# Macaron transformer layer: top-1 expert FFN, rotary attention, expert FFN

A Trainium2 kernel in raw Bass, and a series of changes to it. Each change is traced through the code, then its result is given.

The kernel runs an expert FFN, a rotary attention block and a second expert FFN over 16 sequences held in SBUF as 32 row tiles of `X`. In each FFN, `norm_stats` and `normalise` fill `XN`, `route` picks one expert per row and a place for it, rows are scattered to DRAM by expert, and 48 grouped tiles pass through a pipeline of Tensor, Scalar and Vector slots. Results are gathered back and added to `X` by `add_back`, and `bn_stats` measures each finished row for the next normalisation. Attention runs batch by batch with heads in flight on all engines, using fixed PSUM banks for scores, transposes and sums. Every engine is one in-order program, and counted semaphores order all accesses across engines; `norm_stats` raises a variance count on Vector and waits for the square root that Scalar's `act_sqrt` returns.

## The inputs

The reference program's inputs, by name, type and shape:

~~~text
L0_attn_x: float32 [16, 256, 128]
L0_attn_Wq: float32 [128, 1024]
L0_attn_Wk: float32 [128, 1024]
L0_attn_Wv: float32 [128, 1024]
L0_attn_Wo: float32 [1024, 128]
L0_ffn_Wr: float32 [128, 8]
L0_ffn_br: float32 [8]
L0_ffn_W1: float32 [8, 128, 512]
L0_ffn_b1: float32 [8, 512]
L0_ffn_W2: float32 [8, 512, 128]
L0_ffn_b2: float32 [8, 128]
~~~

## The kernel

This version passes the check below. Parts that the changes do not touch are left out, as marked.

~~~python
from contextlib import ExitStack
import concourse.bass as bass
from concourse import mybir
F32 = mybir.dt.float32
F32R = mybir.dt.float32r
I32 = mybir.dt.int32
U32 = mybir.dt.uint32
ALU = mybir.AluOpType
ACT = mybir.ActivationFunctionType
AX = mybir.AxisListType
P = 128
BATCH, SEQ, D = 16, 256, 128
HEADS, HEAD = 16, 64
EXPERTS, DFF = 8, 512
TILES = BATCH * SEQ // P
QT = SEQ // P
PARTS = 2
PT = TILES // PARTS
NGP = PT + EXPERTS
NG = PARTS * NGP
FC = DFF // P
HALF = HEADS // 2
PAIRS = HALF // 2
EPS = 1e-5
ROW = 4
RING = 4
C_ID, C_LOW, C_ONE = 0, P, 2 * P
C_ROPE = 3 * P
C_DESC = C_ROPE + 4 * QT * HEAD
C_THR = C_DESC + EXPERTS
C_TIX = C_THR + PT
C_ALL = C_TIX + NGP
# ... lines 33 to 59 left out
def macaron_kernel(nc, x, wq, wk, wv, wo, wr, br, w1, b1, w2, b2, consts, out):
    x_t = x.rearrange("b (n p) d -> p (b n) d", p=P)
    out_t = out.rearrange("b (n p) d -> p (b n) d", p=P)
    grouped_x = [nc.dram_tensor(f"grouped_x{k}", [NGP * P, D], F32).ap() for k in range(PARTS)]
    grouped_y = [nc.dram_tensor(f"grouped_y{k}", [NGP * P, D], F32).ap() for k in range(PARTS)]
    with ExitStack() as ctx:
        def sb(name, shape, dt=F32):
            return ctx.enter_context(nc.sbuf_tensor(name, shape, dt))
        def sem(name):
            return ctx.enter_context(nc.semaphore(name))
        bank = [ctx.enter_context(nc.psum_tensor(f"bank{n}", [P, 512], F32)) for n in range(8)]
        con = sb("con", [P, C_ALL])
        X = sb("X", [P, TILES, D])
        XN = sb("XN", [P, TILES, D])
# ... lines 74 to 90 left out
        XNT = sb("XNT", [P, 2, ROW * P])
        R = sb("R", [P, 8, TILES * EXPERTS])
# ... lines 93 to 98 left out
        XG = sb("XG", [P, RING, D])
# ... lines 100 to 103 left out
        HT = shared[:, 2 * DFF:4 * DFF].rearrange("p (r c t) -> p r c t", r=2, c=FC)
        Y = sb("Y", [P, RING, D])
# ... lines 106 to 114 left out
        V = sb("V", [P, 2, QT, 512])
# ... lines 116 to 118 left out
        E = sb("E", [P, 4, QT, SEQ])
        W1_raw = (E[:, :, :, :].rearrange("p r t s -> p (r t s)"), V[:, :, :, :].rearrange("p h t s -> p (h t s)"))
        W1_HALF = EXPERTS * DFF // 2
        ET = sb("ET", [P, 2, QT * SEQ])
        OT = shared[:, :].rearrange("p (j s) -> p j s", j=HEADS // 2)
        ident = con[:, C_ID:C_ID + P]
        lower = con[:, C_LOW:C_LOW + P]
        ones_sq = con[:, C_ONE:C_ONE + P]
        def table(kind, which, tt):
            at = C_ROPE + ((2 * kind + which) * QT + tt) * HEAD
            return con[:, at:at + HEAD]
# ... lines 130 to 210 left out
        LOGIT_BANK, X_BANK = 6, (0, 7)
# ... lines 212 to 237 left out
        def ffn_tensor(pe, s, n):
# ... lines 239 to 259 left out
            def expert(r):
                return pe.snap(experts[r % RING], min_val=0, max_val=EXPERTS - 1)
            def slot(q, r, w1=True, th=True, tx=True, w2=True, ahead=True):
                j, p = q * RING + r, r % 2
                if w1:
                    e = expert(r)
                    pe.wait_ge(s.xt_lo_out, j + 1)
                    if not (isinstance(j, int) and j < 2):
                        pe.wait_ge(s.h_out, j - 1)
                    for a, (xs, ws) in enumerate(((XT_hi, W1_hi), (XT_hi, W1_lo), (XT_lo, W1_hi))):
                        mm = pe.matmul(bank[1 + p][:, :], xs[:, p, :], ws[:, bass.ds(e * DFF, DFF)],
                                       start=(a == 0), stop=(a == 2))
                    mm.then_inc(s.h_mm, 1)
                    if ahead:
                        load_expert(q, r + 1)
                if th:
                    pe.wait_ge(s.h_out, j)
                    if not (isinstance(j, int) and j < 3):
                        pe.wait_ge(s.ht_out, j - 2)
                    for c in range(FC):
                        mm = pe.transpose(bank[3 + (1 - p)][:, c * P:(c + 1) * P],
                                          Hs[:, 1 - p, c * P:(c + 1) * P], ident)
                    mm.then_inc(s.ht_mm, 1)
                if tx:
                    turn_x(j + 2, (r + 2) % RING, q + (r + 2) // RING)
                if w2:
                    e2 = expert(r - 2)
                    pe.wait_ge(s.ht_out, j - 1)
                    if not (isinstance(j, int) and j < 4):
                        pe.wait_ge(s.y_out, j - 3)
                    for c in range(FC):
                        mm = pe.matmul(bank[5 + p][:, 0:D], HT[:, p, c, :],
                                       W2[:, bass.ds(e2 * (FC * D) + c * D, D)],
                                       start=(c == 0), stop=(c == FC - 1))
                    mm.then_inc(s.y_mm, 1)
            pe.wait_ge(s.routed, PARTS)
            pe.wait_ge(w1_lo_set, 2 * (n + 1))
            if n == 0:
# ... lines 298 to 310 left out
        def turn_rows(pe, s, g):
            pe.wait_ge(s.normed, ROW * (g + 1))
            if g >= 2:
                pe.wait_ge(s.turned_out, g - 1)
            for k in range(ROW):
                mm = pe.transpose(bank[g % 2][:, k * P:(k + 1) * P], XN[:, g * ROW + k, :], ident)
            mm.then_inc(s.turned, 1)
        def rank(pe, s, part):
            pe.wait_ge(s.onehot, part + 1)
            cols = slice(part * PT * EXPERTS, (part + 1) * PT * EXPERTS)
            pe.matmul(bank[3][:, cols], lower, R[:, 3, cols], start=True, stop=True)
            pe.matmul(bank[4][:, cols], ones_sq, R[:, 3, cols], start=True, stop=True).then_inc(s.ranked, 1)
        def logits(pe, s, g):
            pe.wait_ge(s.turned_out, g + 1)
            for k in range(ROW):
                t = g * ROW + k
                mm = pe.matmul(bank[LOGIT_BANK][:, t * EXPERTS:(t + 1) * EXPERTS], XNT[:, g % 2, k * P:(k + 1) * P],
                               Wr[:, :], start=True, stop=True)
            mm.then_inc(s.logits, 1)
        def of_part(part):
            return slice(part * PT, (part + 1) * PT)
        def act_sqrt(act, sl, var_ready, count, sqrt_ready):
            act.wait_ge(var_ready, count)
            act.activation(ln[:, 1, sl], ln[:, 0, sl], ACT.Sqrt).then_inc(sqrt_ready, 1)
        def turned_out(act, s, g):
            act.wait_ge(s.turned, g + 1)
            if g >= 2:
                act.wait_ge(s.logits, g - 1)
            act.activation(XNT[:, g % 2, :], bank[g % 2][:, :], ACT.Copy).then_inc(s.turned_out, 1)
        def ffn_scalar(act, s, n):
            for part in range(PARTS):
                if part == 1 or n == 0:
                    act_sqrt(act, of_part(part), s.var_ready, part + 1, s.sqrt_ready)
                    for g in range(part * PT // ROW, (part + 1) * PT // ROW):
                        turned_out(act, s, g)
                if part == 0 and n == 0:
                    act.wait_ge(w1_in, 16 * 2)
                    for k in range(2):
                        act.activation(W1_hi[:, k * W1_HALF:(k + 1) * W1_HALF], W1_raw[k], ACT.Copy
                                       ).then_inc(w1_hi_set, 1)
                cols = slice(part * PT * EXPERTS, (part + 1) * PT * EXPERTS)
                act.wait_ge(s.shifted, part + 1)
                act.activation(R[:, 4, cols], R[:, 1, cols], ACT.Exp).then_inc(s.exped, 1)
            def copy_x(j, p):
                act.wait_ge(s.xt_mm, j + 1)
                if not (isinstance(j, int) and j < 2):
                    act.wait_ge(s.h_mm, j - 1)
                act.activation(XT_hi[:, p, :], bank[X_BANK[p]][:, 0:P], ACT.Copy).then_inc(s.xt_hi_out, 1)
            def slot(j, p, xt=True):
                act.wait_ge(s.h_mm, j + 1)
                if not (isinstance(j, int) and j < 2):
                    act.wait_ge(s.ht_mm, j - 1)
                act.activation(Hs[:, p, :], bank[1 + p][:, :], ACT.Copy).then_inc(s.h_out, 1)
                if xt:
                    copy_x(j + 2, p)
            copy_x(0, 0)
            copy_x(1, 1)
            slot(0, 0)
            slot(1, 1)
            with act.Fori(1, NG // 2 - 1) as q:
                for p in range(2):
                    slot(q * 2 + p, p)
            slot(NG - 2, 0, xt=False)
            slot(NG - 1, 1, xt=False)
        def norm_stats(dve, sl, s_var, s_sqrt, count):
            link(dve, dve.tensor_scalar(ln[:, 0, sl], mv[:, sl, 1], EPS, None, ALU.add))
            dve.drain().then_inc(s_var, 1)
            dve.wait_ge(s_sqrt, count)
            link(dve, dve.reciprocal(ln[:, 2, sl], ln[:, 1, sl]))
            link(dve, dve.tensor_tensor(ln[:, 3, sl], ln[:, 0, sl], ln[:, 2, sl], ALU.mult))
            link(dve, dve.tensor_tensor(ln[:, 4, sl], ln[:, 1, sl], ln[:, 3, sl], ALU.add))
            link(dve, dve.tensor_scalar(ln[:, 3, sl], ln[:, 4, sl], 0.5, None, ALU.mult))
            link(dve, dve.reciprocal(rstd[:, sl], ln[:, 3, sl]))
        def row_stats(dve, part):
# ... lines 385 to 388 left out
            link(dve, ins)
        def aggregate(dve, tiles):
            for t in tiles:
                ins = dve.bn_aggr(mv[:, t, :], stats[:, t, :])
            link(dve, ins)
        def normalise(dve, s, tiles):
            for t in tiles:
                dve.tensor_scalar(XN[:, t, :], X[:, t, :], mv[:, t, 0:1], rstd[:, t:t + 1],
                                  ALU.subtract, ALU.mult).then_inc(s.normed, 1)
        def split_w1(dve, n):
            dve.wait_ge(w1_in, 16 * 2 * (n + 1))
            dve.wait_ge(w1_hi_set, 2)
            for k in range(2):
                cols = slice(k * W1_HALF, (k + 1) * W1_HALF)
                dve.tensor_tensor(W1_lo[:, cols], W1_raw[k], W1_hi[:, cols].bitcast(F32), ALU.subtract
                                  ).then_inc(w1_lo_set, 1)
        def ffn_vector(dve, s, n):
            if n == 0:
                for part in range(PARTS):
                    row_stats(dve, part)
                    if part == 1:
                        route(dve, s, n, 0)
                    aggregate(dve, range(part * PT, (part + 1) * PT))
                    norm_stats(dve, of_part(part), s.var_ready, s.sqrt_ready, part + 1)
                    normalise(dve, s, range(part * PT, (part + 1) * PT))
                split_w1(dve, n)
                route(dve, s, n, 1)
            else:
                dve.wait_ge(wo_added, BATCH)
                for t in range(TILES - QT, TILES):
                    ins = dve.bn_stats(stats[:, t, :], X[:, t, :])
                link(dve, ins)
                aggregate(dve, range(TILES - QT, TILES))
                norm_stats(dve, of_part(1), s.var_ready, s.sqrt_ready, 2)
                normalise(dve, s, range(PT, TILES))
                split_w1(dve, n)
                route(dve, s, n, 1)
            multiply(dve, s, n)
        def route(dve, s, n, part):
            if n == 0 and part == 0:
                dve.wait_ge(b1_turned, 1)
                dve.tensor_copy(b1_col[:, :], bank[5][:, 0:EXPERTS * FC]).then_inc(b1_set, 1)
                dve.wait_ge(b1_set, 1)
                dve.wait_ge(con_in, 16)
                dve.wait_ge(small_in, 16 * 4)
            def te(ap):
                return ap.rearrange("p (t e) -> p t e", e=EXPERTS)
            def et(ap):
                return ap.rearrange("p (e t) -> p e t", t=PT)
            def by_tile(v):
                return v.unsqueeze(2).to_broadcast([P, PT, EXPERTS])
            full = [P, PT, EXPERTS]
            desc = con[:, C_DESC:C_DESC + EXPERTS].unsqueeze(1).to_broadcast(full)
            sl = of_part(part)
            cols = slice(part * PT * EXPERTS, (part + 1) * PT * EXPERTS)
            lg, sh, cand, oh, ex, cnt, inc, exc = (R[:, k, cols] for k in range(8))
            mx, cm, se = (small[:, k, sl] for k in range(3))
            n_of, n_tiles, upto, before, adj = (small[:, k, part * PT:part * PT + EXPERTS] for k in range(3, 8))
            place_f, gate = small[:, 8, sl], small[:, 9, sl]
            dve.wait_ge(s.logits, (part + 1) * PT // ROW)
            link(dve, dve.tensor_tensor(te(lg), te(bank[LOGIT_BANK][:, cols]),
                                        br_all[:, :].unsqueeze(1).to_broadcast(full), ALU.add))
            link(dve, dve.tensor_reduce(mx, te(lg), AX.X, ALU.max))
            dve.tensor_tensor(te(sh), te(lg), by_tile(mx), ALU.subtract).then_inc(s.shifted, 1)
            link(dve, dve.tensor_tensor(te(cand), te(lg), by_tile(mx), ALU.is_equal))
            link(dve, dve.tensor_tensor(te(cand), te(cand), desc, ALU.mult))
            link(dve, dve.tensor_reduce(cm, te(cand), AX.X, ALU.max))
            dve.tensor_tensor(te(oh), te(cand), by_tile(cm), ALU.is_equal).then_inc(s.onehot, 1)
            dve.wait_ge(s.ranked, part + 1)
            link(dve, dve.tensor_copy(et(cnt), te(bank[4][:, cols]).rearrange("p t e -> p e t")))
            dve.wait_ge(const_set, 2)
            link(dve, dve.tensor_tensor_scan(inc, ones[:, :], cnt, 0.0, ALU.mult, ALU.add))
            link(dve, dve.tensor_tensor(exc, inc, cnt, ALU.subtract))
            link(dve, dve.tensor_reduce(n_of, et(cnt), AX.X, ALU.add))
            thr = con[:, C_THR:C_THR + PT].unsqueeze(1).to_broadcast([P, EXPERTS, PT])
            link(dve, dve.tensor_tensor(et(cand), n_of.unsqueeze(2).to_broadcast([P, EXPERTS, PT]), thr, ALU.is_gt))
            link(dve, dve.tensor_reduce(n_tiles, et(cand), AX.X, ALU.add))
            link(dve, dve.tensor_tensor_scan(upto, ones[:, 0:EXPERTS], n_tiles, 0.0, ALU.mult, ALU.add))
            link(dve, dve.tensor_tensor(before, upto, n_tiles, ALU.subtract))
            link(dve, dve.scalar_tensor_tensor(out=adj, in0=before, scalar=float(P), in1=et(exc)[:, :, 0],
                                               op0=ALU.mult, op1=ALU.subtract))
            link(dve, dve.tensor_tensor(et(inc), et(exc), adj.unsqueeze(2).to_broadcast([P, EXPERTS, PT]), ALU.add))
            link(dve, dve.tensor_tensor(te(cand), te(bank[3][:, cols]),
                                        et(inc).rearrange("p e t -> p t e"), ALU.add))
            link(dve, dve.tensor_tensor(cand, cand, oh, ALU.mult))
            link(dve, dve.tensor_reduce(place_f, te(cand), AX.X, ALU.add))
            dve.tensor_copy(place[:, sl], place_f).then_inc(s.placed, 1)
            tiles = slice(part * NGP, (part + 1) * NGP)
            le = [P, NGP, EXPERTS - 1]
            link(dve, dve.tensor_tensor(first_le[:, part, :, :], upto[:, 0:EXPERTS - 1].unsqueeze(1).to_broadcast(le),
                                        con[:, C_TIX:C_TIX + NGP].unsqueeze(2).to_broadcast(le), ALU.is_le))
            link(dve, dve.tensor_reduce(expert_f[:, tiles], first_le[:, part, :, :], AX.X, ALU.add))
            dve.tensor_copy(expert_of[:, tiles], expert_f[:, tiles]).then_inc(s.routed, 1)
            dve.wait_ge(s.exped, part + 1)
            link(dve, dve.tensor_reduce(se, te(ex), AX.X, ALU.add))
            link(dve, dve.reciprocal(gate, se))
            link(dve, dve.tensor_scalar(half_gate[:, sl], gate, 0.5, None, ALU.mult))
        def add_back(dve, s, t):
            row = slice(t, t + 1) if isinstance(t, int) else bass.ds(t, 1)
            dve.scalar_tensor_tensor(out=X[:, row, :].squeeze(1), in0=XN[:, row, :].squeeze(1),
                                     scalar=half_gate[:, row], in1=X[:, row, :].squeeze(1),
                                     op0=ALU.mult, op1=ALU.add).then_inc(s.added, 1)
        def multiply(dve, s, n):
            dve.wait_ge(s.routed, PARTS)
            experts = [dve.alloc_register(f"dve_f{n}_expert{r}") for r in range(RING)]
            def load_expert(q, r):
# ... lines 495 to 497 left out
            def relu(q, r, ahead=True):
                j, p = q * RING + r, r % 2
                e = expert(r)
                dve.wait_ge(s.ht_mm, j + 1)
                if not (isinstance(j, int) and j < 2):
                    dve.wait_ge(s.y_mm, j - 1)
                for c in range(FC):
                    ins = dve.tensor_scalar(HT[:, p, c, :], bank[3 + p][:, c * P:(c + 1) * P],
                                            b1_col[:, bass.ds(e * FC + c, 1)], 0.0, ALU.add, ALU.max)
                ins.then_inc(s.ht_out, 1)
                if ahead:
                    load_expert(q, r + 1)
            def x_lo(j, r):
                dve.wait_ge(s.xt_hi_out, j + 1)
                if not (isinstance(j, int) and j < 2):
                    dve.wait_ge(s.h_mm, j - 1)
                dve.tensor_tensor(XT_lo[:, r % 2, :], bank[X_BANK[r % 2]][:, 0:P], XT_hi[:, r % 2, :].bitcast(F32),
                                  ALU.subtract).then_inc(s.xt_lo_out, 1)
            def add_b2(j, r, stores):
                e = expert(r)
                dve.wait_ge(s.y_mm, j + 1)
                if stores is not None:
                    dve.wait_ge(s.y_stored[r], stores * 16)
                dve.tensor_tensor(Y[:, r, :], bank[5 + r % 2][:, 0:D], b2_all[:, bass.ds(e * D, D)],
                                  ALU.add).then_inc(s.y_out, 1)
# ... lines 523 to 525 left out
            for j in range(RING):
                relu(0, j)
                x_lo(j + 3, j + 3)
                if j >= 1:
                    add_b2(j - 1, j - 1, None)
            last = NG // RING - 1
            back = NG // RING - PT // RING
            def turn(q, groups, end=False):
                for r in range(RING):
                    relu(q, r, ahead=not (end and r == RING - 1))
                    if not end or r + 3 < RING:
                        x_lo(q * RING + (r + 3), r + 3)
                    add_b2(q * RING + (r - 1), (r - 1) % RING, q if r else q - 1)
                    if groups:
                        t = (q - back) * RING + r
                        add_back(dve, s, t)
                        if n == 0:
                            dve.wait_ge(s.added, t + 1)
                            dve.bn_stats(stats[:, bass.ds(t, 1), :].squeeze(1),
                                         X[:, bass.ds(t, 1), :].squeeze(1)).then_inc(s.measured, 1)
            for first, end, groups in ((1, back, ()), (back, back + PT // RING // 2, (0, 1)),
                                       (back + PT // RING // 2, last, (2, 3))):
                for g in groups:
                    dve.wait_ge(s.gathered[g], 16 * ROW)
                with dve.Fori(first, end) as q:
                    turn(q, groups)
            turn(last, True, end=True)
            add_b2(NG - 1, RING - 1, NG // RING - 1)
        def ffn_gpsimd(pool, s, n):
            for part in range(PARTS):
                pool.wait_ge(s.placed, part + 1)
                if n == 0 and part == 0:
                    pool.wait_ge(zero_fill, 16 * PARTS)
                for t in range(part * PT, (part + 1) * PT):
                    pool.indirect_dma_start(out=grouped_x[part], out_offset=bass.IndirectOffsetOnAxis(ap=place[:, t:t + 1], axis=0),
                                            in_=XN[:, t, :], in_offset=None).then_inc(s.scattered[part], 16)
            if n == 0:
                pool.wait_ge(attn_w_in, 16 * 7)
                pool.tensor_copy(w_hi[:, :, :], w_raw[:, :, :]).then_inc(w_hi_set, 1)
                pool.wait_ge(w_hi_set, 1)
                pool.tensor_tensor(w_lo[:, :, :], w_raw[:, :, :], w_hi[:, :, :].bitcast(F32),
                                   ALU.subtract).then_inc(w_lo_set, 1)
            results_stored(pool, s, 0)
            for t in range(PT):
                gather(pool, s, t)
            if n == 1:
                results_stored(pool, s, 1)
                for t in range(PT, TILES):
                    gather(pool, s, t)
        def results_stored(pool, s, part):
            for r in range(RING):
                pool.wait_ge(s.y_stored[r], 16 * (part + 1) * (NGP // RING))
            pool.wait_ge(s.scattered[part], 16 * PT)
        def gather(pool, s, t):
            pool.indirect_dma_start(out=XN[:, t, :], out_offset=None, in_=grouped_y[t // PT],
                                    in_offset=bass.IndirectOffsetOnAxis(ap=place[:, t:t + 1], axis=0)
                                    ).then_inc(s.gathered[t // ROW], 16)
        WO_BANK, LAST_WO_BANK, TX_BANK = 6, 7, 0
        ACT_PROBS = (0, 8, 10)
        REST_AT = 1 + PT // 4
        V_AT = ((4, 5), (6, 7))
        PROB_LAG, TURN_LAG, PV_LAG = 2, 3, 4
        def behind(b, h, lag):
            return (b - 1, h - lag + HEADS) if h < lag else (b, h - lag)
        def pe_turn_x(pe, b, first=False):
            pe.wait_ge(xn_set, b + 1)
            if not first:
                pe.wait_ge(v_set, 4 * b - 1)
            for t in range(QT):
                mm = pe.transpose(bank[TX_BANK][:, t * P:(t + 1) * P], xn[:, t, :], ident)
            mm.then_inc(xT_mm, 1)
        def pe_project(pe, tau, half, m):
            kind, t = m // QT, m % QT
            bk = m % 2
            n = tau if isinstance(tau, int) else tau[0]
            if m == 0:
                pe.wait_ge(xT_lo_set, (tau - half) // 2 + 1 if isinstance(tau, int) else tau[1] + 1)
                if half == 1:
                    pe.wait_ge(v_set, 2 * n - 1)
            elif m == 1:
                if not (isinstance(n, int) and n == 0):
                    pe.wait_ge(v_set, 2 * n)
            else:
                pe.wait_ge(rope_w, 4 * n + m - 1)
            for a, (xs, ws) in enumerate(((xT_hi, w_hi), (xT_hi, w_lo), (xT_lo, w_hi))):
                mm = pe.matmul(bank[bk][:, :], xs[:, t * P:(t + 1) * P], ws[:, 2 * kind + half, :],
                               start=(a == 0), stop=(a == 2))
            mm.then_inc(proj_mm, 1)
        def pe_turn_qk(pe, n, half, j, wo_before=None):
            if j == 0:
                pe.wait_ge(rot_set, 4 * n + 4)
            if not (isinstance(n, int) and n == 0 and j == 0):
                pe.wait_ge(qk_lo_set, 4 * n + j)
            if wo_before is not None:
                pe.wait_ge(wo_added, wo_before)
            for kind in range(2):
                for t in range(QT):
                    mm = pe.transpose(bank[6][:, (kind * QT + t) * P:(kind * QT + t + 1) * P],
                                      rot[:, kind, t, j * P:(j + 1) * P], ident)
            mm.then_inc(turn_mm, 1)
        def pe_scores(pe, b, h, first=False):
            half, i = h // HALF, h % HALF
            j, at = i // 2, HEAD * (i % 2)
            if i % 2 == 0:
                pe.wait_ge(qk_lo_set, 8 * b + 4 * half + j + 1)
            if not first:
                pe.wait_ge(exp_set, HEADS * b + h - 1)
            q = [a[at:at + HEAD, half, j, 0, :] for a in (qk_hi, qk_lo)]
            k = [a[at:at + HEAD, half, j, 1, :] for a in (qk_hi, qk_lo)]
            for t in range(QT):
                for a, (x1, x2) in enumerate(((0, 0), (0, 1), (1, 0))):
                    mm = pe.matmul(bank[2 + h % 2][:, t * SEQ:(t + 1) * SEQ], q[x1][:, t * P:(t + 1) * P], k[x2],
                                   start=(a == 0), stop=(a == 2))
            mm.then_inc(score_mm, 1)
        def pe_turn_e(pe, b, h, first=False):
            if h in ACT_PROBS:
# ... lines 642 to 647 left out
            for kt in range(QT):
                for t in range(QT):
                    mm = pe.transpose(bank[4 + h % 2][:, kt * SEQ + t * P:kt * SEQ + (t + 1) * P],
                                      E[:, h % 4, t, kt * P:(kt + 1) * P], ident)
            mm.then_inc(et_mm, 1)
        def pe_pv(pe, b, h, first=False):
            half, i = h % HEADS // HALF, h % HALF
# ... lines 655 to 660 left out
            for kt in range(QT):
                mm = pe.matmul(bank[7][at:at + HEAD, 0:SEQ], V[:, half, kt, i * HEAD:(i + 1) * HEAD],
                               ET[:, h % 2, kt * SEQ:(kt + 1) * SEQ], start=(kt == 0), stop=(kt == QT - 1))
            mm.then_inc(pv_mm, 1)
        def pe_wo(pe, b, b_prev, last=False):
            pe.wait_ge(ot_set, 8 * (b_prev + 1))
            if not last:
                pe.wait_ge(qk_lo_set, 8 * b + 4)
            for t in range(QT):
                for j in range(HEADS // 2):
                    mm = pe.matmul(bank[LAST_WO_BANK if last else WO_BANK][:, t * D:(t + 1) * D], OT[:, j, t * P:(t + 1) * P], Wo[:, j, :],
                                   start=(j == 0), stop=(j == HEADS // 2 - 1))
            mm.then_inc(wo_mm, 1)
        def pe_batch(pe, b, first=False, last=False):
            for half in range(2):
# ... lines 676 to 679 left out
                for i in range(HALF):
# ... lines 681 to 701 left out
                            logits(pe, ffn[1], g - 1)
                    if prep and i >= 5:
                        pe_turn_qk(pe, tau, tgt, i - 5, wo_before=b if i == 5 and half == 0 and not first else None)
        def attention_tensor(pe):
            pe.wait_ge(w_lo_set, 1)
            pe_turn_x(pe, 0, first=True)
            for m in range(6):
                pe_project(pe, 0, 0, m)
            for j in range(PAIRS - 1):
                pe_turn_qk(pe, 0, 0, j)
            pe_batch(pe, 0, first=True)
            with pe.Fori(1, BATCH - 1) as b:
                pe_batch(pe, b)
            pe_batch(pe, BATCH - 1, last=True)
            for h in range(HEADS, HEADS + PV_LAG):
                if h - TURN_LAG < HEADS:
                    pe_turn_e(pe, BATCH - 1, h - TURN_LAG)
                pe_pv(pe, BATCH - 1, h - PV_LAG)
                if h == HEADS:
                    logits(pe, ffn[1], PT // ROW - 1)
            rank(pe, ffn[1], 0)
            pe_wo(pe, BATCH, BATCH - 1, last=True)
        def act_hi(act, n, half, j):
            act.wait_ge(turn_mm, 4 * n + j + 1)
            act.activation(qk_hi[:, half, j, :, :], bank[6][:, :].rearrange("p (k s) -> p k s", k=2),
                           ACT.Copy).then_inc(qk_hi_set, 1)
        def act_v(act, n, half, t):
            act.wait_ge(proj_mm, 6 * n + 5 + t)
            act.activation(V[:, half, t, :], bank[t % 2][:, :], ACT.Copy).then_inc(v_set, 1)
        def act_x_hi(act, b):
            act.wait_ge(xT_mm, b + 1)
            act.activation(xT_hi[:, :], bank[TX_BANK][:, 0:SEQ], ACT.Copy).then_inc(xT_hi_set, 1)
        def act_ot(act, b, j, first=False):
            act.wait_ge(pv_mm, HEADS * b + 2 * j + 2)
            if not first:
                act.wait_ge(wo_mm, b)
            act.activation(OT[:, j, :], bank[7][:, 0:SEQ], ACT.Copy).then_inc(ot_set, 1)
        def act_et(act, b, h, first=False):
            act.wait_ge(et_mm, HEADS * b + h + 1)
            if not first:
                act.wait_ge(pv_mm, HEADS * b + h - 1)
            act.activation(ET[:, h % 2, :], bank[4 + h % 2][:, :], ACT.Copy).then_inc(et_set, 1)
        def act_exp(act, b, h, first=False):
            act.wait_ge(max_set, HEADS * b + h + 1)
# ... lines 746 to 756 left out
        def act_batch(act, b, first=False, last=False):
            for half in range(2):
                prep = not (last and half == 1)
                tau = 2 * b + half + 1
                tgt = 1 - half
                for i in range(HALF):
                    h = HALF * half + i
                    if last and half == 1 and i > HALF - PT // ROW:
                        turned_out(act, ffn[1], i - (HALF - PT // ROW) - 1)
                    if i == 0 or i == 3:
                        act_hi(act, 2 * b + half, half, 2 if i == 0 else 3)
                    if prep and i >= 6:
                        act_hi(act, tau, tgt, i - 6)
                    if h % 2 == 0 and not (first and h < PV_LAG + 2):
                        eb, eh = behind(b, h, PV_LAG + 2)
                        act_ot(act, eb, eh // 2, first=first)
                    if not (first and h < 1):
                        act_exp(act, *behind(b, h, 1), first=first and h < 5)
                    if not (first and h < TURN_LAG):
                        act_et(act, *behind(b, h, TURN_LAG), first=first and h - TURN_LAG < 2)
                    if (h - PROB_LAG) % HEADS in ACT_PROBS and not (first and h < PROB_LAG):
                        act_prob(act, *behind(b, h, PROB_LAG))
                    if prep and i in V_AT[half]:
                        act_v(act, tau, tgt, V_AT[half].index(i))
                    if half == 0 and i == 6 and not last:
                        act_x_hi(act, b + 1)
                    if last and half == 1 and i == 1:
                        act_sqrt(act, of_part(0), ffn[1].var_ready, 1, ffn[1].sqrt_ready)
        def attention_scalar(act):
            act_sqrt(act, of_part(0), ln2_var, 1, ln2_sqrt)
            act_x_hi(act, 0)
            for t in range(QT):
                act_v(act, 0, 0, t)
            for j in range(PAIRS - 2):
                act_hi(act, 0, 0, j)
            act_batch(act, 0, first=True)
            with act.Fori(1, REST_AT) as b:
                act_batch(act, b)
            act_sqrt(act, of_part(1), ln2_var, 2, ln2_sqrt)
            act.activation(ln[:, 4, 0:1], ones[:, 0:1], ACT.Exp)
            with act.Fori(REST_AT, BATCH - 1) as b:
                act_batch(act, b)
            act_batch(act, BATCH - 1, last=True)
            for h in range(HEADS, HEADS + PV_LAG + 1):
                if h == HEADS:
                    turned_out(act, ffn[1], PT // ROW - 1)
                    act_exp(act, BATCH - 1, HEADS - 1)
                if h % 2 == 0:
                    act_ot(act, BATCH - 1, (h - PV_LAG - 2) // 2)
                if h - TURN_LAG < HEADS:
                    act_et(act, BATCH - 1, h - TURN_LAG)
        def dve_xn(dve, b, first=False):
            if not first:
                dve.wait_ge(xT_mm, b)
            for t in range(QT):
                tile = b * QT + t
                ins = dve.tensor_scalar(xn[:, t, :], X[:, bass.ds(tile, 1), :].squeeze(1) if not isinstance(b, int) else X[:, tile, :],
                                        mv[:, bass.ds(tile, 1), 0:1].squeeze(1), rstd[:, bass.ds(tile, 1)],
                                        ALU.subtract, ALU.mult)
            ins.then_inc(xn_set, 1)
        def dve_x_lo(dve, b):
            dve.wait_ge(xT_hi_set, b + 1)
            dve.tensor_tensor(xT_lo[:, :], bank[TX_BANK][:, 0:SEQ], xT_hi[:, :].bitcast(F32),
                              ALU.subtract).then_inc(xT_lo_set, 1)
        def dve_rope(dve, n, half, m, first=False):
            kind, t = m // QT, m % QT
            dve.wait_ge(proj_mm, 6 * n + m + 1)
            if not (first and m < 2):
                dve.wait_ge(rot_set, 4 * n + m - 1)
            src = bank[m % 2][:, :]
            pb = m % 2
            dve.tensor_tensor(rot_u[:, pb, :].rearrange("p (h d) -> p h d", d=HEAD),
                              src.rearrange("p (h d) -> p h d", d=HEAD),
                              table(kind, 0, t).unsqueeze(1).to_broadcast([P, HALF, HEAD]), ALU.mult)
            dve.tensor_tensor(rot_w[:, pb, :].rearrange("p (h j d) -> p h j d", j=2, h=HALF)[:, :, ::-1, :],
                              src.rearrange("p (h j d) -> p h j d", j=2, h=HALF),
                              table(kind, 1, t).rearrange("p (j d) -> p j d", j=2).unsqueeze(1)
                              .to_broadcast([P, HALF, 2, HEAD // 2]), ALU.mult).then_inc(rope_w, 1)
        def dve_lo(dve, n, half, j):
            dve.wait_ge(qk_hi_set, 4 * n + j + 1)
            dve.tensor_tensor(qk_lo[:, half, j, :, :], bank[6][:, :].rearrange("p (k s) -> p k s", k=2),
                              qk_hi[:, half, j, :, :].bitcast(F32), ALU.subtract).then_inc(qk_lo_set, 1)
        def dve_max(dve, b, h):
            dve.wait_ge(score_mm, HEADS * b + h + 1)
            dve.tensor_reduce(negmax[:, h % 2, :], bank[2 + h % 2][:, :].rearrange("p (t s) -> p t s", t=QT),
                              AX.X, ALU.max, negate=True).then_inc(max_set, 1)
        def dve_prob(dve, b, h):
            dve.wait_ge(exp_set, HEADS * b + h + 1)
            dve.reciprocal(recip[:, h % 2, :], total[:, h % 2, :]).then_inc(recip_set, 1)
            if h in ACT_PROBS:
                return
            dve.wait_ge(recip_set, HEADS * b + h + 1)
            for t in range(QT):
                ins = dve.tensor_scalar(E[:, h % 4, t, :], E[:, h % 4, t, :], recip[:, h % 2, t:t + 1], None, ALU.mult)
            ins.then_inc(prob_set, 1)
        def dve_wo(dve, b, last=False):
            dve.wait_ge(wo_mm, b + 1)
            xs = X[:, bass.ds(b * QT, QT), :]
            dve.tensor_tensor(xs, bank[LAST_WO_BANK if last else WO_BANK][:, 0:QT * D].rearrange("p (t d) -> p t d", t=QT), xs,
                              ALU.add).then_inc(wo_added, 1)
        def dve_measure(dve, b):
            dve.wait_ge(wo_added, b + 1)
            for t in range(QT):
                row = bass.ds(b * QT + t, 1)
                dve.bn_stats(stats[:, row, :].squeeze(1), X[:, row, :].squeeze(1)).then_inc(ffn[1].measured, 1)
        def dve_batch(dve, b, first=False, last=False, rest=False):
            for half in range(2):
                prep = not (last and half == 1)
                tau = 2 * b + half + 1
                tgt = 1 - half
                for i in range(HALF):
                    h = HALF * half + i
                    if i == 0 or (i == 4 and half == 0):
                        dve_lo(dve, 2 * b + half, half, 2 if i == 0 else 3)
                    if prep and i >= 6:
                        dve_lo(dve, tau, tgt, i - 6)
                    if not (first and h < PROB_LAG):
                        dve_prob(dve, *behind(b, h, PROB_LAG))
                    if i == 4 and half == 1:
                        dve_lo(dve, 2 * b + half, half, 3)
                    dve_max(dve, b, h)
                    if half == 0 and i == 5 and not first:
                        dve_wo(dve, b - 1)
                    if half == 0 and i == 4 and not last:
                        dve_xn(dve, b + 1)
                    if prep and i < 4:
                        dve_rope(dve, tau, tgt, i)
                    if half == 0 and i == 6 and not last:
                        dve_x_lo(dve, b + 1)
                    if half == 0 and i == 7 and not first:
                        dve_measure(dve, b - 1)
                    if last and half == 1 and i == 1:
                        dve.wait_ge(ffn[1].measured, PT)
                        aggregate(dve, range(PT))
                        norm_stats(dve, of_part(0), ffn[1].var_ready, ffn[1].sqrt_ready, 1)
                    if last and half == 1 and i == 2:
                        dve.wait_ge(turn_mm, 4 * 2 * BATCH)
                    if last and half == 1 and 2 <= i < 2 + PT // ROW:
                        normalise(dve, ffn[1], range((i - 2) * ROW, (i - 1) * ROW))
                    if half == 1 and i >= 4 and rest:
                        t = PT + (b - 1) * 4 + (i - 4)
                        add_back(dve, ffn[0], t)
                        dve.wait_ge(ffn[0].added, t + 1)
                        dve.bn_stats(stats[:, bass.ds(t, 1), :].squeeze(1),
                                     X[:, bass.ds(t, 1), :].squeeze(1)).then_inc(ffn[0].measured, 1)
        def attention_vector(dve):
            dve.wait_ge(ffn[0].measured, PT)
            aggregate(dve, range(PT))
            norm_stats(dve, of_part(0), ln2_var, ln2_sqrt, 1)
            dve_xn(dve, 0, first=True)
            dve_x_lo(dve, 0)
            for m in range(4):
                dve_rope(dve, 0, 0, m, first=True)
            for j in range(PAIRS - 2):
                dve_lo(dve, 0, 0, j)
            dve_batch(dve, 0, first=True)
            for g in range(PT // ROW, TILES // ROW):
                dve.wait_ge(ffn[0].gathered[g], 16 * ROW)
            with dve.Fori(1, REST_AT) as b:
                dve_batch(dve, b, rest=True)
            dve.wait_ge(ffn[0].measured, TILES)
            aggregate(dve, range(PT, TILES))
            norm_stats(dve, of_part(1), ln2_var, ln2_sqrt, 2)
            with dve.Fori(REST_AT, BATCH - 1) as b:
                dve_batch(dve, b)
            dve_batch(dve, BATCH - 1, last=True)
            for h in range(HEADS - PROB_LAG, HEADS):
                dve_prob(dve, BATCH - 1, h)
            dve.wait_ge(ffn[1].measured, TILES - QT)
            route(dve, ffn[1], 1, 0)
            aggregate(dve, range(PT, TILES - QT))
            dve_wo(dve, BATCH - 1, last=True)
            dve.wait_ge(wo_added, BATCH)
        def pool_rot(pool, n, m):
            pool.wait_ge(rope_w, 4 * n + m + 1)
            if m == 0 and not (isinstance(n, int) and n == 0):
                pool.wait_ge(turn_mm, 4 * n)
            pool.tensor_tensor(rot[:, m // QT, m % QT, :], rot_u[:, m % 2, :], rot_w[:, m % 2, :],
# ... lines 935 to 948 left out
        def load_w1(sp):
            for k in range(2):
                sp.dma_start(W1_raw[k].rearrange("p (e f) -> p e f", e=EXPERTS // 2),
                             w1[k * EXPERTS // 2:(k + 1) * EXPERTS // 2].rearrange("e p f -> p e f")).then_inc(w1_in, 16)
        @block.sync
        def _(sp):
# ... lines 955 to 977 left out
            for g in range(TILES // ROW):
                sp.wait_ge(ffn[1].added, ROW * (g + 1))
                sp.dma_start(out_t[:, ROW * g:ROW * g + ROW, :], X[:, ROW * g:ROW * g + ROW, :]).then_inc(out_done, 16)
            sp.wait_ge(out_done, 16 * (TILES // ROW))
        @block.tensor
        def _(pe):
# ... lines 984 to 1010 left out
def kernel(L0_attn_x, L0_attn_Wq, L0_attn_Wk, L0_attn_Wv, L0_attn_Wo, L0_ffn_Wr, L0_ffn_br, L0_ffn_W1, L0_ffn_b1,
# ... lines 1012 to 1023 left out
    args = [nc.dram_tensor(name, a.shape, mybir.dt.from_np(a.dtype), kind="ExternalInput").ap()
            for name, a in arrays.items()]
    out = nc.dram_tensor("out_0", (BATCH, SEQ, D), F32, kind="ExternalOutput").ap()
# ... lines 1027 to 1030 left out
~~~

## The check

Each version is built for the chip and then run in the instruction-level simulator with its race detector on. The run must end, and the outputs must be finite and agree with the reference within bounds. A version can fail by a data race (a PSUM bank conflict among them), a semaphore race, a deadlock, NaN or inf, wrong values, a read of memory that it has not written, or a refusal by the build. The simulator fills memory that was never written with NaN and refuses most reads of bytes that still belong to an earlier tile.

## Change 1, to the kernel above

~~~diff
--- before.py
+++ after.py
@@ -367,9 +367,13 @@
             copy_x(1, 1)
             slot(0, 0)
             slot(1, 1)
-            with act.Fori(1, NG // 2 - 1) as q:
+            with act.Fori(1, NG // 2 - 2) as q:
                 for p in range(2):
                     slot(q * 2 + p, p)
+            slot(NG - 4, 0)
+            if n == 0:
+                act_sqrt(act, slice(0, PT - RING), ln2_var, 1, ln2_sqrt)
+            slot(NG - 3, 1)
             slot(NG - 2, 0, xt=False)
             slot(NG - 1, 1, xt=False)
         def norm_stats(dve, sl, s_var, s_sqrt, count):
@@ -535,10 +539,11 @@
                     relu(q, r, ahead=not (end and r == RING - 1))
                     if not end or r + 3 < RING:
                         x_lo(q * RING + (r + 3), r + 3)
+                    t = (q - back) * RING + r
+                    if groups:
+                        add_back(dve, s, t)
                     add_b2(q * RING + (r - 1), (r - 1) % RING, q if r else q - 1)
                     if groups:
-                        t = (q - back) * RING + r
-                        add_back(dve, s, t)
                         if n == 0:
                             dve.wait_ge(s.added, t + 1)
                             dve.bn_stats(stats[:, bass.ds(t, 1), :].squeeze(1),
@@ -549,6 +554,10 @@
                     dve.wait_ge(s.gathered[g], 16 * ROW)
                 with dve.Fori(first, end) as q:
                     turn(q, groups)
+            if n == 0:
+                dve.wait_ge(s.measured, PT - RING)
+                aggregate(dve, range(PT - RING))
+                norm_stats(dve, slice(0, PT - RING), ln2_var, ln2_sqrt, 1)
             turn(last, True, end=True)
             add_b2(NG - 1, RING - 1, NG // RING - 1)
         def ffn_gpsimd(pool, s, n):
@@ -783,7 +792,6 @@
                     if last and half == 1 and i == 1:
                         act_sqrt(act, of_part(0), ffn[1].var_ready, 1, ffn[1].sqrt_ready)
         def attention_scalar(act):
-            act_sqrt(act, of_part(0), ln2_var, 1, ln2_sqrt)
             act_x_hi(act, 0)
             for t in range(QT):
                 act_v(act, 0, 0, t)
@@ -792,7 +800,7 @@
             act_batch(act, 0, first=True)
             with act.Fori(1, REST_AT) as b:
                 act_batch(act, b)
-            act_sqrt(act, of_part(1), ln2_var, 2, ln2_sqrt)
+            act_sqrt(act, slice(PT - RING, TILES), ln2_var, 2, ln2_sqrt)
             act.activation(ln[:, 4, 0:1], ones[:, 0:1], ACT.Exp)
             with act.Fori(REST_AT, BATCH - 1) as b:
                 act_batch(act, b)
@@ -915,8 +923,8 @@
             with dve.Fori(1, REST_AT) as b:
                 dve_batch(dve, b, rest=True)
             dve.wait_ge(ffn[0].measured, TILES)
-            aggregate(dve, range(PT, TILES))
-            norm_stats(dve, of_part(1), ln2_var, ln2_sqrt, 2)
+            aggregate(dve, range(PT - RING, TILES))
+            norm_stats(dve, slice(PT - RING, TILES), ln2_var, ln2_sqrt, 2)
             with dve.Fori(REST_AT, BATCH - 1) as b:
                 dve_batch(dve, b)
             dve_batch(dve, BATCH - 1, last=True)
~~~

The change computes `ln2` statistics for the first `PT - RING` tiles inside `multiply`, moves the first `ln2` `act_sqrt` between two late slots, and widens the later statistics. Two things are to be checked: whether each `norm_stats` call on `ln2_var`, including the first one in `attention_vector`, has its own matching `act_sqrt`, and whether `slot(NG - 4, 0)` completes without Vector work from `turn(last, True, end=True)`.

Vector calls `norm_stats` on `ln2_var` three times: `slice(0, PT - RING)` with count 1, `of_part(0)` in `attention_vector` with count 1, and `slice(PT - RING, TILES)` with count 2. Scalar has two calls, waiting for 1 and 2. The `of_part(0)` call raises `ln2_var` to 2 and passes its own wait on the root left from `multiply`. Scalar's second `act_sqrt` may therefore read `ln[:, 0, sl]`, columns 12 to 31, as soon as its loop to `REST_AT` ends. The third `norm_stats` opens with `dve.tensor_scalar(ln[:, 0, sl], mv[:, sl, 1], EPS, None, ALU.add)` on the same columns. Vector's waits on Scalar before it, `qk_hi_set`, `exp_set` and `xT_hi_set`, name only Scalar work queued ahead of that root. Write and read of `ln` are unordered: a data race.

`slot(NG - 4, 0)` is j = 44. Its product needs `xt_lo_out` >= 45, from `x_lo` in turn q = 10, and Vector's `x_lo` at j = 46, in that turn too, already waits for the slot's `copy_x(46, 0)`. The last turn is queued behind, so this place holds.

Verdict: it fails with a data race.

Result: the version failed with a data race.

~~~text
RaceCondition: Single-core race (core 0)
WRITE(ln) without proper synchronization with prior op READ(ln) which is Activation instruction #484, but this WRITE is only synchronized with Activation instructions through #479.
Prior Instruction I-4227 : ACT Activation wait:S[ln2_var]>=2 out=[dt.float32@ln_set+44:[[192, 128], [1, 20]]] in=[dt.float32@ln_set+12:[[192, 128], [1, 20]], 0, 1, 0] func=ActivationFunctionType.Sqrt  update:S[ln2_sqrt]++1
Current Instruction I-6873 : DVE TensorScalarPtr wait:S[dve_step]>=77 out=[dt.float32@ln_set+12:[[192, 128], [1, 20]]] in=[dt.float32@mv_set+25:[[64, 128], [2, 20]], 0.00001] op0=AluOpType.add reverse0=False op1=AluOpType.bypass reverse1=False apply_transpose=False is_tensor_scalar_addr=False is_scalar_tensor_tensor=False is_tensor_tensor_scan=False negate_second_output=False  update:S[dve_step]++1
~~~

## Change 2, to the kernel above

~~~diff
--- before.py
+++ after.py
@@ -367,9 +367,13 @@
             copy_x(1, 1)
             slot(0, 0)
             slot(1, 1)
-            with act.Fori(1, NG // 2 - 1) as q:
+            with act.Fori(1, NG // 2 - 2) as q:
                 for p in range(2):
                     slot(q * 2 + p, p)
+            slot(NG - 4, 0)
+            if n == 0:
+                act_sqrt(act, slice(0, PT - RING), ln2_var, 1, ln2_sqrt)
+            slot(NG - 3, 1)
             slot(NG - 2, 0, xt=False)
             slot(NG - 1, 1, xt=False)
         def norm_stats(dve, sl, s_var, s_sqrt, count):
@@ -535,10 +539,11 @@
                     relu(q, r, ahead=not (end and r == RING - 1))
                     if not end or r + 3 < RING:
                         x_lo(q * RING + (r + 3), r + 3)
+                    t = (q - back) * RING + r
+                    if groups:
+                        add_back(dve, s, t)
                     add_b2(q * RING + (r - 1), (r - 1) % RING, q if r else q - 1)
                     if groups:
-                        t = (q - back) * RING + r
-                        add_back(dve, s, t)
                         if n == 0:
                             dve.wait_ge(s.added, t + 1)
                             dve.bn_stats(stats[:, bass.ds(t, 1), :].squeeze(1),
@@ -549,6 +554,10 @@
                     dve.wait_ge(s.gathered[g], 16 * ROW)
                 with dve.Fori(first, end) as q:
                     turn(q, groups)
+            if n == 0:
+                dve.wait_ge(s.measured, PT - RING)
+                aggregate(dve, range(PT - RING))
+                norm_stats(dve, slice(0, PT - RING), ln2_var, ln2_sqrt, 1)
             turn(last, True, end=True)
             add_b2(NG - 1, RING - 1, NG // RING - 1)
         def ffn_gpsimd(pool, s, n):
@@ -783,7 +792,6 @@
                     if last and half == 1 and i == 1:
                         act_sqrt(act, of_part(0), ffn[1].var_ready, 1, ffn[1].sqrt_ready)
         def attention_scalar(act):
-            act_sqrt(act, of_part(0), ln2_var, 1, ln2_sqrt)
             act_x_hi(act, 0)
             for t in range(QT):
                 act_v(act, 0, 0, t)
@@ -792,7 +800,7 @@
             act_batch(act, 0, first=True)
             with act.Fori(1, REST_AT) as b:
                 act_batch(act, b)
-            act_sqrt(act, of_part(1), ln2_var, 2, ln2_sqrt)
+            act_sqrt(act, slice(PT - RING, TILES), ln2_var, 2, ln2_sqrt)
             act.activation(ln[:, 4, 0:1], ones[:, 0:1], ACT.Exp)
             with act.Fori(REST_AT, BATCH - 1) as b:
                 act_batch(act, b)
@@ -900,9 +908,6 @@
                         dve.bn_stats(stats[:, bass.ds(t, 1), :].squeeze(1),
                                      X[:, bass.ds(t, 1), :].squeeze(1)).then_inc(ffn[0].measured, 1)
         def attention_vector(dve):
-            dve.wait_ge(ffn[0].measured, PT)
-            aggregate(dve, range(PT))
-            norm_stats(dve, of_part(0), ln2_var, ln2_sqrt, 1)
             dve_xn(dve, 0, first=True)
             dve_x_lo(dve, 0)
             for m in range(4):
@@ -915,8 +920,8 @@
             with dve.Fori(1, REST_AT) as b:
                 dve_batch(dve, b, rest=True)
             dve.wait_ge(ffn[0].measured, TILES)
-            aggregate(dve, range(PT, TILES))
-            norm_stats(dve, of_part(1), ln2_var, ln2_sqrt, 2)
+            aggregate(dve, range(PT - RING, TILES))
+            norm_stats(dve, slice(PT - RING, TILES), ln2_var, ln2_sqrt, 2)
             with dve.Fori(REST_AT, BATCH - 1) as b:
                 dve_batch(dve, b)
             dve_batch(dve, BATCH - 1, last=True)
~~~

The change moves the first `ln2` statistics from the start of attention into the end of the first FFN, covers `PT - RING` tiles there, and leaves the rest to the later call. Two things are to be checked: whether `slot(NG - 4, 0)` completes without Vector work from `turn(last, True, end=True)`, and whether every `dve_xn` before the second `norm_stats` reads only `rstd` tiles below `PT - RING`.

Scalar's `slot(NG - 4, 0)` is j = 44: it waits for `h_mm` >= 45 and `ht_mm` >= 43, then `copy_x(46, 0)` raises `xt_hi_out` to 47. Tensor's product 44 needs `xt_lo_out` >= 45 and the transposes after it `ht_out` >= 42, both from Vector's turn q = 10. Vector's `x_lo` at j = 46 waits for that 47 inside turn 10, so the last turn, queued behind, cannot be needed. Turn 10 also needs `ht_mm` 44 and `y_mm` 43, from Tensor's slot 44, whose `h_out` >= 44 comes from Scalar's slot 43. Vector thus reaches `norm_stats`, gives `ln2_var` 1, and `act_sqrt` answers.

`REST_AT` is 5. Before the second `norm_stats`, `dve_xn` serves batch 0 and, called as `dve_xn(dve, b + 1)` in batches 0 to 4, batches 1 to 5: tiles 0 to 11. `multiply` wrote `rstd` for exactly those 12. Batch 6 starts at tile 12, after the second call, which waits for `measured` 32 = 12 + 4 + 16 and covers tiles 12 to 31. Each slice has its own `act_sqrt`.

Verdict: it passes the check.

Result: the version passed the check.

## Change 3, on top of change 2

~~~diff
--- before.py
+++ after.py
@@ -338,19 +338,26 @@
                 act.wait_ge(s.logits, g - 1)
             act.activation(XNT[:, g % 2, :], bank[g % 2][:, :], ACT.Copy).then_inc(s.turned_out, 1)
         def ffn_scalar(act, s, n):
-            for part in range(PARTS):
-                if part == 1 or n == 0:
-                    act_sqrt(act, of_part(part), s.var_ready, part + 1, s.sqrt_ready)
-                    for g in range(part * PT // ROW, (part + 1) * PT // ROW):
-                        turned_out(act, s, g)
-                if part == 0 and n == 0:
-                    act.wait_ge(w1_in, 16 * 2)
-                    for k in range(2):
-                        act.activation(W1_hi[:, k * W1_HALF:(k + 1) * W1_HALF], W1_raw[k], ACT.Copy
-                                       ).then_inc(w1_hi_set, 1)
+            def exps(part):
                 cols = slice(part * PT * EXPERTS, (part + 1) * PT * EXPERTS)
                 act.wait_ge(s.shifted, part + 1)
                 act.activation(R[:, 4, cols], R[:, 1, cols], ACT.Exp).then_inc(s.exped, 1)
+            if n == 0:
+                act_sqrt(act, of_part(0), s.var_ready, 1, s.sqrt_ready)
+                for g in range(PT // ROW):
+                    turned_out(act, s, g)
+                act_sqrt(act, of_part(1), s.var_ready, 2, s.sqrt_ready)
+                act.wait_ge(w1_in, 16 * 2)
+                for k in range(2):
+                    act.activation(W1_hi[:, k * W1_HALF:(k + 1) * W1_HALF], W1_raw[k], ACT.Copy
+                                   ).then_inc(w1_hi_set, 1)
+                exps(0)
+            else:
+                exps(0)
+                act_sqrt(act, of_part(1), s.var_ready, 2, s.sqrt_ready)
+            for g in range(PT // ROW, TILES // ROW):
+                turned_out(act, s, g)
+            exps(1)
             def copy_x(j, p):
                 act.wait_ge(s.xt_mm, j + 1)
                 if not (isinstance(j, int) and j < 2):
@@ -410,11 +417,10 @@
             if n == 0:
                 for part in range(PARTS):
                     row_stats(dve, part)
-                    if part == 1:
-                        route(dve, s, n, 0)
                     aggregate(dve, range(part * PT, (part + 1) * PT))
                     norm_stats(dve, of_part(part), s.var_ready, s.sqrt_ready, part + 1)
                     normalise(dve, s, range(part * PT, (part + 1) * PT))
+                route(dve, s, n, 0)
                 split_w1(dve, n)
                 route(dve, s, n, 1)
             else:
@@ -589,7 +595,8 @@
             pool.indirect_dma_start(out=XN[:, t, :], out_offset=None, in_=grouped_y[t // PT],
                                     in_offset=bass.IndirectOffsetOnAxis(ap=place[:, t:t + 1], axis=0)
                                     ).then_inc(s.gathered[t // ROW], 16)
-        WO_BANK, LAST_WO_BANK, TX_BANK = 6, 7, 0
+        WO_BANK, LAST_WO_BANK, TX_BANK, QK_BANK = 6, 7, 0, 6
+        FIRST_QK_BANK = (4, 5, 6)
         ACT_PROBS = (0, 8, 10)
         REST_AT = 1 + PT // 4
         V_AT = ((4, 5), (6, 7))
@@ -620,16 +627,16 @@
                 mm = pe.matmul(bank[bk][:, :], xs[:, t * P:(t + 1) * P], ws[:, 2 * kind + half, :],
                                start=(a == 0), stop=(a == 2))
             mm.then_inc(proj_mm, 1)
-        def pe_turn_qk(pe, n, half, j, wo_before=None):
+        def pe_turn_qk(pe, n, half, j, wo_before=None, at=QK_BANK):
             if j == 0:
                 pe.wait_ge(rot_set, 4 * n + 4)
-            if not (isinstance(n, int) and n == 0 and j == 0):
+            if not (isinstance(n, int) and n == 0 and j < 3):
                 pe.wait_ge(qk_lo_set, 4 * n + j)
             if wo_before is not None:
                 pe.wait_ge(wo_added, wo_before)
             for kind in range(2):
                 for t in range(QT):
-                    mm = pe.transpose(bank[6][:, (kind * QT + t) * P:(kind * QT + t + 1) * P],
+                    mm = pe.transpose(bank[at][:, (kind * QT + t) * P:(kind * QT + t + 1) * P],
                                       rot[:, kind, t, j * P:(j + 1) * P], ident)
             mm.then_inc(turn_mm, 1)
         def pe_scores(pe, b, h, first=False):
@@ -717,7 +724,7 @@
             for m in range(6):
                 pe_project(pe, 0, 0, m)
             for j in range(PAIRS - 1):
-                pe_turn_qk(pe, 0, 0, j)
+                pe_turn_qk(pe, 0, 0, j, at=FIRST_QK_BANK[j])
             pe_batch(pe, 0, first=True)
             with pe.Fori(1, BATCH - 1) as b:
                 pe_batch(pe, b)
@@ -730,9 +737,9 @@
                     logits(pe, ffn[1], PT // ROW - 1)
             rank(pe, ffn[1], 0)
             pe_wo(pe, BATCH, BATCH - 1, last=True)
-        def act_hi(act, n, half, j):
+        def act_hi(act, n, half, j, at=QK_BANK):
             act.wait_ge(turn_mm, 4 * n + j + 1)
-            act.activation(qk_hi[:, half, j, :, :], bank[6][:, :].rearrange("p (k s) -> p k s", k=2),
+            act.activation(qk_hi[:, half, j, :, :], bank[at][:, :].rearrange("p (k s) -> p k s", k=2),
                            ACT.Copy).then_inc(qk_hi_set, 1)
         def act_v(act, n, half, t):
             act.wait_ge(proj_mm, 6 * n + 5 + t)
@@ -796,7 +803,7 @@
             for t in range(QT):
                 act_v(act, 0, 0, t)
             for j in range(PAIRS - 2):
-                act_hi(act, 0, 0, j)
+                act_hi(act, 0, 0, j, at=FIRST_QK_BANK[j])
             act_batch(act, 0, first=True)
             with act.Fori(1, REST_AT) as b:
                 act_batch(act, b)
@@ -840,9 +847,9 @@
                               src.rearrange("p (h j d) -> p h j d", j=2, h=HALF),
                               table(kind, 1, t).rearrange("p (j d) -> p j d", j=2).unsqueeze(1)
                               .to_broadcast([P, HALF, 2, HEAD // 2]), ALU.mult).then_inc(rope_w, 1)
-        def dve_lo(dve, n, half, j):
+        def dve_lo(dve, n, half, j, at=QK_BANK):
             dve.wait_ge(qk_hi_set, 4 * n + j + 1)
-            dve.tensor_tensor(qk_lo[:, half, j, :, :], bank[6][:, :].rearrange("p (k s) -> p k s", k=2),
+            dve.tensor_tensor(qk_lo[:, half, j, :, :], bank[at][:, :].rearrange("p (k s) -> p k s", k=2),
                               qk_hi[:, half, j, :, :].bitcast(F32), ALU.subtract).then_inc(qk_lo_set, 1)
         def dve_max(dve, b, h):
             dve.wait_ge(score_mm, HEADS * b + h + 1)
@@ -913,7 +920,7 @@
             for m in range(4):
                 dve_rope(dve, 0, 0, m, first=True)
             for j in range(PAIRS - 2):
-                dve_lo(dve, 0, 0, j)
+                dve_lo(dve, 0, 0, j, at=FIRST_QK_BANK[j])
             dve_batch(dve, 0, first=True)
             for g in range(PT // ROW, TILES // ROW):
                 dve.wait_ge(ffn[0].gathered[g], 16 * ROW)
~~~

The change runs the first FFN's `route` of part 0 after both parts are normalised, reorders the Scalar work to match, and spreads the first three `pe_turn_qk` outputs over banks 4, 5 and 6. Two things are to be checked: whether `act_hi` and `dve_lo` finish with `bank[4]` and `bank[5]` before `pe_turn_e` writes them, and whether the waits on `shifted`, `onehot` and `sqrt_ready` form no cycle.

For n = 0, `pe_turn_qk` writes j = 0, 1, 2 to banks 4, 5, 6. It waits for `rot_set`, which follows the `rope_w` of `dve_rope`, and Vector's reads of these banks in the first FFN are queued ahead of that. `act_hi` and `dve_lo` read j = 0, 1 from `FIRST_QK_BANK[j]` and j = 2 from bank 6, after `turn_mm` and `qk_hi_set` reach j + 1. `pe_turn_e` for head 0 needs that head's scores, which wait for `qk_lo_set` >= 1, so bank 4 is free. Head 1's `E` is scaled by `dve_prob`, queued behind `dve_max(dve, b, h)` for head 2; that waits for `score_mm` >= 3, and those scores wait for `qk_lo_set` >= 2, so bank 5 is free.

Vector runs both `norm_stats` before `route`. Scalar's second `act_sqrt` stands behind `turned_out` for g = 0 to 3, which need only `normed` 16 from Vector, and `turned` and the first two `logits` from Tensor, so `sqrt_ready` reaches 2. `route` of part 0 then waits for `logits` 4, raises `shifted` for `exps(0)` and `onehot` for `rank`, and gets `exped` and `ranked` back. `turned_out` for g = 4 follows `exps(0)`, so later `logits` enter bank 6 after Vector has read part 0's. No wait looks back at a later step.

Verdict: it passes the check.

Result: the version passed the check.

## Change 4, on top of change 2

~~~diff
--- before.py
+++ after.py
@@ -792,6 +792,7 @@
                     if last and half == 1 and i == 1:
                         act_sqrt(act, of_part(0), ffn[1].var_ready, 1, ffn[1].sqrt_ready)
         def attention_scalar(act):
+            act_sqrt(act, of_part(0), ln2_var, 1, ln2_sqrt)
             act_x_hi(act, 0)
             for t in range(QT):
                 act_v(act, 0, 0, t)
~~~

The change adds an `act_sqrt` over `of_part(0)`, waiting for `ln2_var` at 1 and incrementing `ln2_sqrt`, at the start of `attention_scalar`. Two things are to be checked: whether `ln2_sqrt` reaches 2 only after the square root over `slice(PT - RING, TILES)`, and whether the added call's accesses to `ln[:, 0, 0:PT]` and `ln[:, 1, 0:PT]` are ordered against those of `norm_stats`.

In the version it starts from, `ln2_sqrt` takes two increments: 1 from the `act_sqrt` after `slot(NG - 4, 0)`, and 2 from the one over `slice(PT - RING, TILES)` behind Scalar's loop to `REST_AT`. The added call waits for `ln2_var` >= 1, which `multiply` gave in the FFN, so it runs at once and makes the count 2. Vector's second `norm_stats` waits for 2 and then runs `dve.reciprocal(ln[:, 2, sl], ln[:, 1, sl])` over columns 12 to 31. Scalar writes those columns in the call that now brings 3, and Vector's other waits on Scalar, `qk_hi_set`, `exp_set` and `xT_hi_set`, name work queued ahead of it. The read of `ln` is unordered against that write: a data race.

Ahead of the added call, Scalar's slot 47 waits for `h_mm` >= 48, whose product waits for `x_lo` at j = 47, queued behind the `norm_stats` in `multiply`. Vector's next write of `ln[:, 0, sl]` follows its wait for `xT_hi_set`, which Scalar raises behind the added call, and its next read of `ln[:, 1, sl]` waits for the added increment itself. The added accesses are ordered; the early count alone does the harm.

Verdict: it fails with a data race.

Result: the version failed with a data race.

~~~text
RaceCondition: Single-core race (core 0)
READ(ln) without proper synchronization with prior op WRITE(ln) which is Activation instruction #485, but this READ is only synchronized with Activation instructions through #480.
Prior Instruction I-4229 : ACT Activation wait:S[ln2_var]>=2 out=[dt.float32@ln_set+44:[[192, 128], [1, 20]]] in=[dt.float32@ln_set+12:[[192, 128], [1, 20]], 0, 1, 0] func=ActivationFunctionType.Sqrt  update:S[ln2_sqrt]++1
Current Instruction I-6847 : DVE Reciprocal wait:S[ln2_sqrt]>=2 out=[dt.float32@ln_set+76:[[192, 128], [1, 20]]] in=[dt.float32@ln_set+44:[[192, 128], [1, 20]]]  update:S[dve_step]++1
~~~

## Change 5, on top of change 3

~~~diff
--- before.py
+++ after.py
@@ -420,7 +420,6 @@
                     aggregate(dve, range(part * PT, (part + 1) * PT))
                     norm_stats(dve, of_part(part), s.var_ready, s.sqrt_ready, part + 1)
                     normalise(dve, s, range(part * PT, (part + 1) * PT))
-                route(dve, s, n, 0)
                 split_w1(dve, n)
                 route(dve, s, n, 1)
             else:
@@ -545,11 +544,10 @@
                     relu(q, r, ahead=not (end and r == RING - 1))
                     if not end or r + 3 < RING:
                         x_lo(q * RING + (r + 3), r + 3)
-                    t = (q - back) * RING + r
-                    if groups:
-                        add_back(dve, s, t)
                     add_b2(q * RING + (r - 1), (r - 1) % RING, q if r else q - 1)
                     if groups:
+                        t = (q - back) * RING + r
+                        add_back(dve, s, t)
                         if n == 0:
                             dve.wait_ge(s.added, t + 1)
                             dve.bn_stats(stats[:, bass.ds(t, 1), :].squeeze(1),
~~~

The change deletes the call `route(dve, s, n, 0)` from the `n == 0` branch of `ffn_vector` and places `add_back` after `add_b2` in `turn`. Two things are to be checked: whether `shifted`, `onehot`, `placed` and `routed` still reach every count that is waited for in the first FFN, and whether each `bn_stats` in `turn` still follows the `added` increment of its row of `X`.

`shifted`, `onehot`, `placed` and `routed` are raised inside `route`, once per call. The first FFN keeps one call, `route(dve, s, n, 1)`, while `multiply` and `ffn_tensor` wait for `routed` >= `PARTS`, 2. The stop comes sooner. Scalar's `exps(0)` waits for `shifted` >= 1, ahead of every `turned_out` for g = 4 to 7. Vector's remaining `route` opens with `dve.wait_ge(s.logits, (part + 1) * PT // ROW)`, which is 8, ahead of its own `shifted`. `logits` for g = 4 waits for `turned_out` >= 5, so that count stays at 4. Vector waits for Tensor's `logits`, those wait for Scalar, and Scalar waits for Vector. Tensor's `rank` of part 0 also waits for Vector directly, at `onehot` >= 1, and `ffn_gpsimd` waits for `placed` >= 1.

In `turn`, `dve.wait_ge(s.added, t + 1)` still stands between `add_back` and `bn_stats`, so that order holds, but `multiply` is never entered. The deleted call also made the copy into `b1_col` and part 0's `place` and `half_gate`; their readers lie behind the same stop, so the deadlock is met first.

Verdict: it deadlocks.

Result: the version deadlocked.

~~~text
DeadlockException: Deadlock detected!
simulate(): machine quiescent with 22 timeline(s) still parked — deadlock:
  core 0 I-3724: parked on SemWait { wait: SyncWait { sync_type: semaphore, id: 125, ant_name: Some("f0_shifted"), wait_mode: sem_ge_imm, wait_value: Some(1), wait_reg: None }, receive_overhead_ns: 8 }
  core 0 I-3726: parked on DeviceAcquire { device: Engine { engine: Activation, component: WAIT_STAGE }, role: OTHER, parts: DeviceParts { mask: 65535, mode: 0 } }
  core 0 I-4916: parked on SemWait { wait: SyncWait { sync_type: semaphore, id: 124, ant_name: Some("f0_logits"), wait_mode: sem_ge_imm, wait_value: Some(8), wait_reg: None }, receive_overhead_ns: 7 }
  core 0 I-4918: parked on DeviceAcquire { device: Engine { engine: DVE, component: WAIT_STAGE }, role: OTHER, parts: DeviceParts { mask: 65535, mode: 0 } }
[cut]
~~~
